# A change to a kernel

A Trainium2 kernel in Tile for eight cores. Each change is traced through the code before it is run; then its result is given, and at the end why.

## The inputs

From the reference program:

~~~python
kernel_name = 'mk_xattn_ffn_d2_seqx_r8_c124a0'
~~~

The reference program's inputs, by name, type and shape, before any split over the cores:

~~~text
x: bfloat16 [16, 128, 256]
ctx_512: bfloat16 [16, 128, 64]
L0_ffn_expert_bias: bfloat16 [8]
L0_ffn_gate_w: bfloat16 [8, 256]
L0_ffn_w1: bfloat16 [8, 128, 256]
L0_ffn_w2: bfloat16 [8, 256, 128]
L0_ffn_w3: bfloat16 [8, 128, 256]
L0_ffn_sw1: bfloat16 [128, 256]
L0_ffn_sw2: bfloat16 [256, 128]
L0_ffn_sw3: bfloat16 [128, 256]
L1_xattn_Wq: bfloat16 [256, 256]
L1_xattn_Wkv_expand: bfloat16 [512, 64]
L1_xattn_Wout: bfloat16 [256, 256]
L1_ffn_w1: bfloat16 [1024, 256]
L1_ffn_w2: bfloat16 [256, 1024]
~~~

## The kernel

This version passes the check below.

~~~python
import concourse.tile as tile
import concourse.bass as bass
from concourse import mybir
A = mybir.AluOpType
AF = mybir.ActivationFunctionType
AX = mybir.AxisListType
F32 = mybir.dt.float32
BF = mybir.dt.bfloat16
F16 = mybir.dt.float16
U32 = mybir.dt.uint32
C8 = ("core_a", "core_b", "hbm")
MAGIC = 12582912.0
NEG = -30000.0
def input_shard_spec():
    return {"x": (C8, None, None), "ctx_512": (C8, None, None)}
def kernel(tc, ins, outs):
    nc = tc.nc
    ins = {k: (v[:, :, :] if len(v.shape) == 3 else v[:, :] if len(v.shape) == 2 else v[:]) for k, v in ins.items()}
    with tc.sbuf_pool(name="sb", bufs=1) as sb, tc.psum_pool(name="ps", bufs=1) as ps:
        def T(shape, dt, name):
            return sb.tile(shape, dt, name=name)
        def P2(dt=F32):
            return ps.tile([128, 1024], F32, name="sc", tag="sc", bufs=2)
        def P1(shape, dt=F32):
            return ps.tile(shape, dt, name="m", tag="m", bufs=4)
        steps = []
        def at(t, fn):
            steps.append((t, len(steps), fn))
        dcopy = nc.vector.tensor_copy
        acopy = nc.scalar.copy
        x = [T([128, 256], BF, f"x{b}") for b in range(2)]
        ct = T([128, 2, 64], BF, "ct")
        gw = T([8, 256], BF, "gw")
        bias = T([128, 8], BF, "bias")
        wkv = T([128, 4, 64], BF, "wkv")
        f1 = T([128, 8, 256], BF, "f1")
        f2 = T([128, 2, 1024], BF, "f2")
        w1T = T([128, 2, 1024], BF, "w1T")
        w3T = T([128, 2, 1024], BF, "w3T")
        swT = T([128, 2, 2, 128], BF, "swT")
        w2T = T([128, 1, 2048], BF, "w2T")
        sw2T = T([128, 1, 256], BF, "sw2T")
        wqT = T([128, 2, 256], BF, "wqT")
        woT = T([128, 2, 256], BF, "woT")
        def loads():
            nc.sync.dma_start(out=x[0][:], in_=ins["x"][0])
            nc.scalar.dma_start(out=ct[:], in_=ins["ctx_512"].rearrange("b t d -> t b d"))
            nc.sync.dma_start(out=x[1][:], in_=ins["x"][1])
            nc.sync.dma_start(out=f1[:], in_=ins["L1_ffn_w1"].rearrange("(b p) d -> p b d", p=128))
            nc.sync.dma_start(out=f2[:], in_=ins["L1_ffn_w2"].rearrange("(b p) d -> p b d", p=128))
            nc.scalar.dma_start(out=gw[:], in_=ins["L0_ffn_gate_w"])
            nc.scalar.dma_start(out=bias[:], in_=ins["L0_ffn_expert_bias"].partition_broadcast(128))
            nc.scalar.dma_start(out=wkv[:], in_=ins["L1_xattn_Wkv_expand"].rearrange("(b p) l -> p b l", p=128))
            nc.sync.dma_start_transpose(out=w1T[:], in_=ins["L0_ffn_w1"].rearrange("e h d -> (e h) d"))
            nc.sync.dma_start_transpose(out=w3T[:], in_=ins["L0_ffn_w3"].rearrange("e h d -> (e h) d"))
            nc.sync.dma_start_transpose(out=swT[:, :, 0, :], in_=ins["L0_ffn_sw1"])
            nc.sync.dma_start_transpose(out=swT[:, :, 1, :], in_=ins["L0_ffn_sw3"])
            nc.sync.dma_start_transpose(out=w2T[:], in_=ins["L0_ffn_w2"].rearrange("e d h -> (e d) h"))
            nc.sync.dma_start_transpose(out=sw2T[:], in_=ins["L0_ffn_sw2"])
            nc.sync.dma_start_transpose(out=wqT[:], in_=ins["L1_xattn_Wq"])
            nc.sync.dma_start_transpose(out=woT[:], in_=ins["L1_xattn_Wout"])
        at(0, loads)
        idf = T([128, 128], F16, "idf")
        idb = T([128, 128], BF, "idb")
        mh = T([128, 1], F32, "mh")
        eps = T([128, 1], F32, "eps")
        wz = T([128, 1], F32, "wz")
        cm = [T([128, 4, 256], BF, f"cm{b}") for b in range(2)]
        v0 = T([128, 2, 8, 9], BF, "v0")
        v1 = T([128, 2, 16, 17], BF, "v1")
        iot = T([128, 8], F32, "iot")
        cb = T([128, 128], BF, "cb")
        def consts():
            nc.vector.memset(eps[:], 1e-5)
            nc.scalar.activation(wz[:], eps[:], AF.Ln)
            nc.scalar.activation(wz[:], wz[:], AF.Exp)
            nc.vector.memset(cm[0][:], 0.0)
            nc.vector.memset(cm[1][:], 0.0)
            nc.vector.memset(v0[:], 1.0)
            nc.gpsimd.memset(idf[:], 0.0)
            nc.gpsimd.affine_select(out=idf[:], in_=idf[:], compare_op=A.not_equal, fill=1.0, base=0, pattern=[[-1, 128]], channel_multiplier=1)
            nc.gpsimd.tensor_copy(idb[:], idf[:])
            nc.gpsimd.memset(mh[:], -0.5)
            nc.gpsimd.memset(cb[:], 0.0)
            nc.gpsimd.affine_select(out=cb[:], in_=cb[:], compare_op=A.is_ge, fill=NEG, base=0, pattern=[[1, 128]], channel_multiplier=-1)
            nc.gpsimd.iota(iot[:], pattern=[[1, 8]], base=0, channel_multiplier=0, allow_small_or_imprecise_dtypes=True)
        at(0.1, consts)
        def ln(b, xin, nm, t, mode):
            st = T([128, 6], F32, f"st{nm}{b}")
            mv = T([128, 2], F32, f"mv{nm}{b}")
            rs = T([128, 1], F32, f"rs{nm}{b}")
            ve = T([128, 1], F32, f"ve{nm}{b}")
            def stats():
                nc.vector.bn_stats(out=st[:], in_=xin)
                nc.vector.bn_aggr(out=mv[:], in_=st[:])
                if mode == "pool":
                    nc.gpsimd.tensor_tensor(out=ve[:], in0=mv[:, 1:2], in1=eps[:], op=A.add)
                    nc.gpsimd.tensor_tensor(out=rs[:], in0=ve[:], in1=mh[:], op=A.pow)
            def root():
                nc.scalar.activation(ve[:], mv[:, 1:2], AF.Ln, bias=eps[:])
                nc.scalar.activation(rs[:], ve[:], AF.Exp, scale=-0.5)
            at(t, stats)
            if mode != "pool":
                at(t + 0.5, root)
            return mv, rs
        def layernorm(b, xin, nm, t, mode):
            mv, rs = ln(b, xin, nm, t, mode)
            xn = T([128, 256], F16, f"xn{nm}{b}")
            at(t + 0.9, lambda: nc.vector.tensor_scalar(out=xn[:], in0=xin, scalar1=mv[:, 0:1], scalar2=rs[:], op0=A.subtract, op1=A.mult))
            return xn
        def transp(b, src, nm, dt, ident, t, eng, n=2, dte=0.3):
            o = T([128, n, 128], dt, f"T{nm}{b}")
            h = {}
            def pe():
                h["p"] = pt = P1([128, n, 128], dt)
                for k in range(n):
                    nc.tensor.transpose(pt[:, k, :], src[:, k * 128:(k + 1) * 128], ident[:])
            at(t, pe)
            at(t + dte, lambda: eng(o[:], h["p"][:]))
            return o
        ctv = ct[:].rearrange("p b (k d) -> p b k d", d=8)
        kT0 = [[T([128, 4, 128], BF, f"kT0{b}{t}") for t in range(2)] for b in range(2)]
        def cprep(b, t0, engs):
            def cmk():
                for g in range(4):
                    nc.gpsimd.tensor_copy(cm[b][:, g, :].rearrange("p (k g d) -> p k g d", g=4, d=8)[:, :, g, :], ctv[:, b])
            at(t0, cmk)
            for t in range(2):
                h = {}
                def pe(t=t, h=h):
                    h["p"] = pt = P1([128, 4, 128], BF)
                    for g in range(4):
                        nc.tensor.transpose(pt[:, g, :], cm[b][:, g, t * 128:(t + 1) * 128], idb[:])
                at(t0 + 0.4 + 0.3 * t, pe)
                at(t0 + 0.7 + 0.3 * t, lambda t=t, h=h: engs[t](kT0[b][t][:], h["p"][:]))
        cprep(0, 2.6, (acopy, acopy))
        cprep(1, 3.5, (dcopy, dcopy))
        def vprep():
            nc.gpsimd.tensor_copy(v0[:, :, :, 0:8], ctv)
            nc.gpsimd.memset(v1[:], 1.0)
        at(3.6, vprep)
        qT = []
        for b in range(2):
            xn = layernorm(b, x[b][:], "a", 2.5 + 0.45 * b, "act")
            qT.append(transp(b, xn, "q", F16, idf, 3.7 + 0.45 * b, dcopy))
        E0 = [[[T([128, 2, 4, 128], F16, f"E0{b}{t}{r}") for r in range(2)] for t in range(2)] for b in range(2)]
        x1 = [T([128, 256], F32, f"x1{b}") for b in range(2)]
        def attn0(b):
            h = {}
            def alloc():
                h["po"] = P1([128, 32, 9])
            def scores(t, rp):
                sc = P2()
                scv = sc[:].rearrange("p (r g q) -> p r g q", r=2, g=4)
                for g in range(4):
                    for r2 in range(2):
                        r = (rp * 2 + r2) * 32
                        nc.tensor.matmul(scv[:, r2, g, :], lhsT=kT0[b][t][r:r + 32, g, :], rhs=qT[b][r:r + 32, t, :], start=True, stop=True)
                nc.scalar.activation(E0[b][t][rp][:], scv, AF.Exp, scale=float(8 ** -0.5))
            def pv(t, rp):
                po = h["po"]
                for r2 in range(2):
                    for g in range(4):
                        kv = t * 4 + rp * 2 + r2
                        nc.tensor.matmul(po[:, kv * 4 + g, :], lhsT=E0[b][t][rp][:, r2, g, :], rhs=v0[:, b, kv, :], start=True, stop=True)
            t0 = 4.4 + 3.6 * b
            at(t0, alloc)
            for i, (t, rp) in enumerate(((0, 0), (0, 1), (1, 0), (1, 1))):
                at(t0 + 0.9 * i, lambda t=t, rp=rp: scores(t, rp))
                at(t0 + 0.9 * i + 1.35, lambda t=t, rp=rp: pv(t, rp))
            rz = T([128, 32], F32, f"rz0{b}")
            o = T([128, 32, 8], F32, f"o0{b}")
            def norm():
                po = h["po"]
                nc.vector.reciprocal(out=rz[:], in_=po[:, :, 8])
                nc.vector.tensor_tensor(out=o[:], in0=po[:, :, 0:8], in1=rz[:].unsqueeze(2).to_broadcast([128, 32, 8]), op=A.mult)
                nc.vector.tensor_tensor(out=x1[b][:], in0=o[:].rearrange("p a d -> p (a d)"), in1=x[b][:], op=A.add)
            at(t0 + 4.2, norm)
        attn0(0)
        attn0(1)
        gT = T([128, 2, 8], BF, "gT")
        bias2 = T([128, 8], F32, "bias2")
        ctT = T([64, 2, 128], BF, "ctT")
        wkvT = T([64, 4, 128], BF, "wkvT")
        pm = T([128, 2], F32, "pm")
        kT1 = T([128, 2, 2, 2, 128], BF, "kT1")
        def gprep():
            ptg = P1([128, 2, 8], BF)
            for k in range(2):
                nc.tensor.transpose(ptg[:, k, :], gw[:, k * 128:(k + 1) * 128], idb[0:8, 0:8])
            dcopy(gT[:], ptg[:])
            nc.vector.tensor_scalar_add(out=bias2[:], in0=bias[:], scalar1=0.5)
            nc.vector.tensor_reduce(out=pm[:], in_=idf[:].rearrange("p (a r c) -> p r a c", r=2, c=16), axis=AX.XY, op=A.add)
        at(5.3, gprep)
        def kv1a():
            ptc = P1([64, 2, 128], BF)
            for b in range(2):
                nc.tensor.transpose(ptc[:, b, :], ct[:, b, :], idb[:])
            dcopy(ctT[:], ptc[:])
            ptw = P1([64, 4, 128], BF)
            for j in range(4):
                nc.tensor.transpose(ptw[:, j, :], wkv[:, j, :], idb[:])
            dcopy(wkvT[:], ptw[:])
        at(5.6, kv1a)
        hk = {}
        def kv1b():
            hk["pk"] = pk = P1([128, 2, 256])
            for t in range(2):
                nc.tensor.matmul(pk[:, t, :], lhsT=wkvT[:, t, :], rhs=ctT[:].rearrange("p b k -> p (b k)"), start=True, stop=True)
            hk["pv"] = pv = P1([128, 2, 256])
            for b in range(2):
                nc.tensor.matmul(pv[:, b, :], lhsT=ctT[:, b, :], rhs=wkvT[:, 2:4, :].rearrange("p j c -> p (j c)"), start=True, stop=True)
        at(6.5, kv1b)
        def kv1c():
            for par in range(2):
                nc.vector.tensor_scalar(out=kT1[:, par].rearrange("p t b k -> p (t b k)"), in0=hk["pk"][:].rearrange("p t k -> p (t k)"), scalar1=pm[:, par:par + 1], scalar2=None, op0=A.mult)
            dcopy(v1[:, :, :, 0:16], hk["pv"][:].rearrange("p b (h d) -> p b h d", d=16))
        at(6.8, kv1c)
        def ternary(w, nblk, ncol, nm, tsum, tcmp, cmp_eng, tsub, dt_cmp):
            asum = T([128, nblk], F32, f"as{nm}")
            s = T([128, nblk], F32, f"s{nm}")
            th = T([128, nblk], F32, f"th{nm}")
            nth = T([128, nblk], F32, f"nth{nm}")
            a = T([128, nblk, ncol], BF, f"ta{nm}")
            c = T([128, nblk, ncol], BF, f"tb{nm}")
            q = T([128, nblk * ncol], BF, f"tq{nm}")
            o = T([128, 16, 128], BF, f"tT{nm}")
            hb = nblk // 2
            for i in range(2):
                at(tsum + 1.1 * i, lambda i=i: nc.vector.tensor_reduce(out=asum[:, i * hb:(i + 1) * hb], in_=w[:, i * hb:(i + 1) * hb], axis=AX.X, op=A.add, apply_absolute_value=True))
            def sc():
                nc.gpsimd.tensor_scalar(out=s[:], in0=asum[:], scalar1=1.0 / ncol, scalar2=1e-5, op0=A.mult, op1=A.max)
                nc.gpsimd.tensor_scalar(out=th[:], in0=s[:], scalar1=0.5, scalar2=None, op0=A.mult)
                nc.gpsimd.tensor_scalar(out=nth[:], in0=s[:], scalar1=-0.5, scalar2=None, op0=A.mult)
            at(tsum + 2.3, sc)
            for j in range(nblk):
                def cmp(j=j):
                    cmp_eng.tensor_scalar(out=a[:, j], in0=w[:, j], scalar1=th[:, j:j + 1], scalar2=s[:, j:j + 1], op0=A.is_gt, op1=A.mult)
                    cmp_eng.tensor_scalar(out=c[:, j], in0=w[:, j], scalar1=nth[:, j:j + 1], scalar2=s[:, j:j + 1], op0=A.is_lt, op1=A.mult)
                at(tcmp + dt_cmp * j, cmp)
            av = a[:].rearrange("p j c -> p (j c)")
            cv = c[:].rearrange("p j c -> p (j c)")
            for i in range(4):
                at(tsub + 1.0 * i, lambda i=i: nc.gpsimd.tensor_tensor(out=q[:, i * 512:(i + 1) * 512], in0=av[:, i * 512:(i + 1) * 512], in1=cv[:, i * 512:(i + 1) * 512], op=A.subtract))
            at(tsub + 4.2, lambda: nc.sync.dma_start_transpose(out=o[:], in_=q[:]))
            return o
        w1q = ternary(f1, 8, 256, "w1", 5.2, 8.0, nc.gpsimd, 14.0, 0.7)
        w2q = ternary(f2, 2, 1024, "w2", 7.4, 10.2, nc.gpsimd, 20.0, 1.8)
        w1qv = w1q[:].rearrange("p (j k) c -> p k j c", k=2)
        w2qv = w2q[:].rearrange("p (j k) c -> p k j c", k=8)
        x2 = [T([128, 256], F32, f"x2{b}") for b in range(2)]
        moe_t = (11.4, 15.2)
        def moe(b):
            tb = moe_t[b]
            xn = layernorm(b, x1[b][:], "b", tb - 2.0, ("act", "pool")[b])
            xT2 = transp(b, xn, "m", F16, idf, tb - 0.7, (acopy, dcopy)[b])
            h = {}
            th = T([128, 8], F32, f"gth{b}")
            bz = T([128, 8], F32, f"bz{b}")
            s = T([128, 8], F32, f"gs{b}")
            m8 = T([128, 8], F32, f"m8{b}")
            i8 = T([128, 8], U32, f"i8{b}")
            i8f = T([128, 8], F32, f"i8f{b}")
            s0 = T([128, 8], F32, f"s0{b}")
            s1 = T([128, 8], F32, f"s1{b}")
            sm = T([128, 8], F32, f"sm{b}")
            def gate():
                lg = P1([128, 8])
                for k in range(2):
                    nc.tensor.matmul(lg[:], lhsT=xT2[:, k, :], rhs=gT[:, k, :], start=(k == 0), stop=(k == 1))
                if b == 0:
                    nc.scalar.activation(th[:], lg[:], AF.Exp, scale=-1.0)
                    nc.vector.tensor_scalar_add(out=th[:], in0=th[:], scalar1=1.0)
                    nc.vector.reciprocal(out=s[:], in_=th[:])
                else:
                    nc.scalar.activation(th[:], lg[:], AF.Tanh, scale=0.5)
                    nc.vector.tensor_scalar(out=s[:], in0=th[:], scalar1=0.5, scalar2=0.5, op0=A.mult, op1=A.add)
                nc.vector.tensor_tensor(out=bz[:], in0=s[:], in1=bias[:], op=A.add)
                nc.vector.max(out=m8[:], in_=bz[:])
                nc.vector.max_index(out=i8[:], in_max=m8[:], in_values=bz[:])
                dcopy(i8f[:], i8[:])
                nc.vector.scalar_tensor_tensor(out=s0[:], in0=iot[:], scalar=i8f[:, 0:1], in1=s[:], op0=A.is_equal, op1=A.mult)
                nc.vector.scalar_tensor_tensor(out=s1[:], in0=iot[:], scalar=i8f[:, 1:2], in1=s[:], op0=A.is_equal, op1=A.mult)
                nc.vector.tensor_add(out=sm[:], in0=s0[:], in1=s1[:])
            at(tb, gate)
            sil = T([128, 9, 128], BF, f"sil{b}")
            z = T([128, 9, 128], BF, f"z{b}")
            zT = T([128, 9, 128], BF, f"zT{b}")
            def up(hf):
                h[hf] = sc = P2()
                h13 = sc[:].rearrange("p (j c) -> p j c", j=2)
                for j, wT in ((0, w1T), (1, w3T)):
                    for k in range(2):
                        nc.tensor.matmul(h13[:, j, :], lhsT=xT2[:, k, :], rhs=wT[:, k, hf * 512:(hf + 1) * 512], start=(k == 0), stop=(k == 1))
            def act(hf):
                h13 = h[hf][:].rearrange("p (j c) -> p j c", j=2)
                for e4 in range(4):
                    e = hf * 4 + e4
                    nc.scalar.activation(sil[:, e, :], h13[:, 0, e4 * 128:(e4 + 1) * 128], AF.Silu, scale=sm[:, e:e + 1])
                    nc.vector.scalar_tensor_tensor(out=z[:, e, :], in0=h13[:, 1, e4 * 128:(e4 + 1) * 128], scalar=sm[:, e:e + 1], in1=sil[:, e, :], op0=A.mult, op1=A.mult)
            def shared():
                h["s"] = ph = P1([128, 256])
                for k in range(2):
                    nc.tensor.matmul(ph[:], lhsT=xT2[:, k, :], rhs=swT[:, k].rearrange("p j c -> p (j c)"), start=(k == 0), stop=(k == 1))
            def shact():
                ph = h["s"]
                nc.scalar.activation(sil[:, 8, :], ph[:, 0:128], AF.Silu)
                nc.vector.tensor_tensor(out=z[:, 8, :], in0=ph[:, 128:256], in1=sil[:, 8, :], op=A.mult)
            def ztr(lo, hi):
                h[lo, hi] = pt = P1([128, hi - lo, 128], BF)
                for e in range(lo, hi):
                    nc.tensor.transpose(pt[:, e - lo, :], z[:, e, :], idb[:])
            def zev(lo, hi, eng):
                eng(zT[:, lo:hi, :], h[lo, hi][:])
            def down(lo, hi):
                if lo == 0:
                    h["y"] = P1([128, 256])
                py = h["y"]
                for e in range(lo, hi):
                    rhs = w2T[:, 0, e * 256:(e + 1) * 256] if e < 8 else sw2T[:, 0, :]
                    nc.tensor.matmul(py[:], lhsT=zT[:, e, :], rhs=rhs, start=(e == 0), stop=(e == 8))
            at(tb + 0.1, lambda: up(0))
            at(tb + 1.6, lambda: act(0))
            at(tb + 0.2, lambda: shared())
            at(tb + 0.3, lambda: up(1))
            at(tb + 2.6, shact)
            at(tb + 2.7, lambda: act(1))
            at(tb + 2.9, lambda: ztr(0, 4))
            at(tb + 3.2, lambda: zev(0, 4, dcopy))
            at(tb + 3.9, lambda: ztr(4, 9))
            at(tb + 4.2, lambda: zev(4, 9, dcopy))
            at(tb + 4.0, lambda: down(0, 4))
            at(tb + 4.5, lambda: down(4, 9))
            at(tb + 6.0, lambda: nc.vector.tensor_tensor(out=x2[b][:], in0=h["y"][:], in1=x1[b][:], op=A.add))
        moe(0)
        moe(1)
        x3 = [T([128, 256], F32, f"x3{b}") for b in range(2)]
        cb4 = cb[:].unsqueeze(1).to_broadcast([128, 4, 128])
        l1_t = (19.6, 23.4)
        def attn1(b):
            tb = l1_t[b]
            xn = layernorm(b, x2[b][:], "c", tb - 2.0, "pool")
            xT3 = transp(b, xn, "l", F16, idf, tb - 0.7, dcopy)
            h = {}
            q1 = T([128, 2, 128], BF, f"q1{b}")
            E1 = [T([128, 2, 2, 2, 128], BF, f"E1{b}{r}") for r in range(2)]
            def qproj():
                h["q"] = pq = P1([128, 2, 128])
                for t in range(2):
                    for k in range(2):
                        nc.tensor.matmul(pq[:, t, :], lhsT=wqT[:, k, t * 128:(t + 1) * 128], rhs=xT3[:, k, :], start=(k == 0), stop=(k == 1))
            at(tb, qproj)
            at(tb + 0.4, lambda: dcopy(q1[:], h["q"][:]))
            def mask(rp):
                h[rp] = sc = P2()
                for r2 in range(2):
                    nc.tensor.matmul(sc[:, r2 * 512:(r2 + 1) * 512].rearrange("p (a q) -> p a q", a=4), lhsT=idb[:], rhs=cb4, start=True, stop=False)
            def scores(rp):
                scv = h[rp][:].rearrange("p (r t j q) -> p r t j q", r=2, t=2, j=2)
                for t in range(2):
                    for j in range(2):
                        for r2 in range(2):
                            r = (rp * 2 + r2) * 32
                            nc.tensor.matmul(scv[:, r2, t, j, :], lhsT=kT1[r:r + 32, j, t, b, :], rhs=q1[r:r + 32, t, :], start=False, stop=(t == 1 and j == 1))
                nc.scalar.activation(E1[rp][:], scv, AF.Exp, scale=0.25)
            def pv(rp):
                if rp == 0:
                    h["po"] = P1([128, 16, 17])
                po = h["po"]
                for r2 in range(2):
                    for t in range(2):
                        for j in range(2):
                            hd = t * 8 + (rp * 2 + r2) * 2 + j
                            nc.tensor.matmul(po[:, hd, :], lhsT=E1[rp][:, r2, t, j, :], rhs=v1[:, b, hd, :], start=True, stop=True)
            at(tb - 1.5, lambda: mask(0))
            at(tb - 0.65, lambda: mask(1))
            at(tb + 0.9, lambda: scores(0))
            at(tb + 1.3, lambda: scores(1))
            at(tb + 2.2, lambda: pv(0))
            at(tb + 3.0, lambda: pv(1))
            rz = T([128, 16], F32, f"rz1{b}")
            o = T([128, 16, 16], BF, f"o1{b}")
            def norm():
                po = h["po"]
                nc.vector.reciprocal(out=rz[:], in_=po[:, :, 16])
                nc.vector.tensor_tensor(out=o[:], in0=po[:, :, 0:16], in1=rz[:].unsqueeze(2).to_broadcast([128, 16, 16]), op=A.mult)
            at(tb + 3.4, norm)
            oT = transp(b, o[:].rearrange("p a d -> p (a d)"), "o", BF, idb, tb + 4.2, dcopy)
            def wout():
                h["w"] = pw = P1([128, 256])
                for k in range(2):
                    nc.tensor.matmul(pw[:], lhsT=oT[:, k, :], rhs=woT[:, k, :], start=(k == 0), stop=(k == 1))
            at(tb + 4.8, wout)
            at(tb + 5.4, lambda: nc.vector.tensor_tensor(out=x3[b][:], in0=h["w"][:], in1=x2[b][:], op=A.add))
        attn1(0)
        attn1(1)
        mine = [T([128, 256], BF, f"mine{b}") for b in range(2)]
        every = [T([128, 8, 256], BF, f"every{b}") for b in range(2)]
        ff_t = (27.8, 31.6)
        SH = 1536.0
        def ffn(b):
            tb = ff_t[b]
            mv, rs = ln(b, x3[b][:], "d", tb - 2.7, "pool")
            xc = T([128, 256], F32, f"xc{b}")
            mx = T([128, 1], F32, f"mx{b}")
            am = T([128, 1], F32, f"am{b}")
            ra = T([128, 1], F32, f"ra{b}")
            qs = T([128, 1], F32, f"qs{b}")
            stok = T([128, 1], F32, f"stok{b}")
            xi = T([128, 256], F16, f"xi{b}")
            def q1():
                nc.vector.tensor_scalar(out=xc[:], in0=x3[b][:], scalar1=mv[:, 0:1], scalar2=None, op0=A.subtract)
                nc.vector.tensor_reduce(out=mx[:], in_=xc[:], axis=AX.X, op=A.max, apply_absolute_value=True)
                nc.vector.tensor_scalar(out=am[:], in0=mx[:], scalar1=rs[:], scalar2=1e-5, op0=A.mult, op1=A.max)
                nc.vector.reciprocal(out=ra[:], in_=am[:])
                nc.vector.tensor_scalar(out=qs[:], in0=ra[:], scalar1=rs[:], scalar2=127.0, op0=A.mult, op1=A.mult)
                nc.vector.tensor_scalar(out=xi[:], in0=xc[:], scalar1=qs[:], scalar2=SH, op0=A.mult, op1=A.add)
                nc.vector.tensor_scalar(out=stok[:], in0=am[:], scalar1=1.0 / 127.0, scalar2=None, op0=A.mult)
            at(tb - 2.0, q1)
            def unshift(o, i):
                nc.vector.tensor_scalar(out=o, in0=i, scalar1=SH, scalar2=127.0, op0=A.subtract, op1=A.min)
            xiT = transp(b, xi, "f", F16, idf, tb - 0.6, unshift)
            h = {}
            def up():
                h["h"] = sc = P2()
                for c in range(2):
                    for k in range(2):
                        nc.tensor.matmul(sc[:, c * 512:(c + 1) * 512].rearrange("p (j c) -> p j c", j=4), lhsT=xiT[:, k, :], rhs=w1qv[:, k, c * 4:(c + 1) * 4, :], start=(k == 0), stop=(k == 1))
            at(tb, up)
            g = T([128, 2, 512], F32, f"g{b}")
            mg = T([128, 2], F32, f"mg{b}")
            def gelu():
                for c in range(2):
                    nc.scalar.activation(g[:, c], h["h"][:, c * 512:(c + 1) * 512], AF.Gelu_apprx_tanh, scale=stok[:])
                    nc.vector.tensor_reduce(out=mg[:, c:c + 1], in_=g[:, c], axis=AX.X, op=A.max, apply_absolute_value=True)
            at(tb + 1.0, gelu)
            am2 = T([128, 1], F32, f"am2{b}")
            ra2 = T([128, 1], F32, f"ra2{b}")
            q2 = T([128, 1], F32, f"q2{b}")
            st2 = T([128, 1], F32, f"st2{b}")
            gi = T([128, 2, 512], F16, f"gi{b}")
            def quant():
                nc.vector.tensor_scalar(out=am2[:], in0=mg[:, 0:1], scalar1=mg[:, 1:2], scalar2=1e-5, op0=A.max, op1=A.max)
                nc.vector.reciprocal(out=ra2[:], in_=am2[:])
                nc.vector.tensor_scalar(out=q2[:], in0=ra2[:], scalar1=127.0, scalar2=None, op0=A.mult)
                nc.vector.tensor_scalar(out=gi[:, 0], in0=g[:, 0], scalar1=q2[:], scalar2=SH, op0=A.mult, op1=A.add)
                nc.vector.tensor_scalar(out=gi[:, 1], in0=g[:, 1], scalar1=q2[:], scalar2=SH, op0=A.mult, op1=A.add)
                nc.vector.tensor_scalar(out=st2[:], in0=am2[:], scalar1=1.0 / 127.0, scalar2=None, op0=A.mult)
            at(tb + 2.8, quant)
            giT = []
            for c in range(2):
                giT.append(transp(f"{b}{c}", gi[:, c, :], "g", F16, idf, tb + 3.9 + 0.35 * c, unshift, n=4))
            def down(c):
                if c == 0:
                    h["y"] = P1([128, 256])
                py = h["y"]
                for k in range(4):
                    nc.tensor.matmul(py[:].rearrange("p (j c) -> p j c", j=2), lhsT=giT[c][:, k, :], rhs=w2qv[:, c * 4 + k], start=(c + k == 0), stop=(c == 1 and k == 3))
            at(tb + 4.6, lambda: down(0))
            at(tb + 5.2, lambda: down(1))
            at(tb + 6.2, lambda: nc.vector.scalar_tensor_tensor(out=mine[b][:], in0=h["y"][:], scalar=st2[:], in1=x3[b][:], op0=A.mult, op1=A.add))
        ffn(0)
        ffn(1)
        ET = mybir.EngineType
        with tc.manual_schedule(engines={ET.PE, ET.Activation, ET.DVE, ET.Pool, ET.SP}):
            for _, _, fn in sorted(steps, key=lambda s: s[:2]):
                fn()
            with tc.collective(replica_groups=[list(range(8))], shared_outs=[every[0][:], every[1][:]], sems=2) as cc:
                incs = [cc.remote_dma_broadcast_einops(every[b][:], mine[b][:], remote_sem=cc.sems[b], repeat="R p f -> S p R f") for b in range(2)]
                for b in range(2):
                    cc.wait_inc(cc.sems[b], incs[b], acquire=[every[b][:]])
            ov = outs[0].rearrange("(r b) t d -> b t r d", b=2)
            for b in range(2):
                nc.sync.dma_start(out=ov[b], in_=every[b][:])
~~~

## The check

Each version is built for the chip and then run in the instruction-level simulator with its race detector on. The run must end, and the outputs must be finite and agree with the reference within bounds. A version can fail by a data race, a semaphore race, a deadlock, NaN or inf, wrong values, a read of memory that it has not written, or a refusal by the build. The simulator fills memory that was never written with NaN and refuses most reads of bytes that still belong to an earlier tile. Tile gives a tile its slot at its first write; tiles of one tag take their slots in the order in which the code first writes them, while other ready work may be reordered; a deadlock over slots is found when the kernel is built.

## Change 1, to the kernel above

~~~diff
--- before.py
+++ after.py
@@ -19,10 +19,13 @@
     with tc.sbuf_pool(name="sb", bufs=1) as sb, tc.psum_pool(name="ps", bufs=1) as ps:
         def T(shape, dt, name):
             return sb.tile(shape, dt, name=name)
-        def P2(dt=F32):
-            return ps.tile([128, 1024], F32, name="sc", tag="sc", bufs=2)
+        def PA():
+            return ps.tile([128, 512], F32, name="pa", tag="pa", bufs=4)
+        def PO(shape):
+            return ps.tile(shape, F32, name="po", tag="po", bufs=2)
         def P1(shape, dt=F32):
-            return ps.tile(shape, dt, name="m", tag="m", bufs=4)
+            return ps.tile(shape, dt, name="m", tag="m", bufs=2)
+        SH = 1536.0
         steps = []
         def at(t, fn):
             steps.append((t, len(steps), fn))
@@ -72,8 +75,7 @@
         cb = T([128, 128], BF, "cb")
         def consts():
             nc.vector.memset(eps[:], 1e-5)
-            nc.scalar.activation(wz[:], eps[:], AF.Ln)
-            nc.scalar.activation(wz[:], wz[:], AF.Exp)
+            nc.scalar.activation(wz[:], eps[:], AF.Exp)
             nc.vector.memset(cm[0][:], 0.0)
             nc.vector.memset(cm[1][:], 0.0)
             nc.vector.memset(v0[:], 1.0)
@@ -85,7 +87,7 @@
             nc.gpsimd.affine_select(out=cb[:], in_=cb[:], compare_op=A.is_ge, fill=NEG, base=0, pattern=[[1, 128]], channel_multiplier=-1)
             nc.gpsimd.iota(iot[:], pattern=[[1, 8]], base=0, channel_multiplier=0, allow_small_or_imprecise_dtypes=True)
         at(0.1, consts)
-        def ln(b, xin, nm, t, mode):
+        def ln(b, xin, nm, t):
             st = T([128, 6], F32, f"st{nm}{b}")
             mv = T([128, 2], F32, f"mv{nm}{b}")
             rs = T([128, 1], F32, f"rs{nm}{b}")
@@ -93,20 +95,14 @@
             def stats():
                 nc.vector.bn_stats(out=st[:], in_=xin)
                 nc.vector.bn_aggr(out=mv[:], in_=st[:])
-                if mode == "pool":
-                    nc.gpsimd.tensor_tensor(out=ve[:], in0=mv[:, 1:2], in1=eps[:], op=A.add)
-                    nc.gpsimd.tensor_tensor(out=rs[:], in0=ve[:], in1=mh[:], op=A.pow)
-            def root():
-                nc.scalar.activation(ve[:], mv[:, 1:2], AF.Ln, bias=eps[:])
-                nc.scalar.activation(rs[:], ve[:], AF.Exp, scale=-0.5)
+                nc.gpsimd.tensor_tensor(out=ve[:], in0=mv[:, 1:2], in1=eps[:], op=A.add)
+                nc.gpsimd.tensor_tensor(out=rs[:], in0=ve[:], in1=mh[:], op=A.pow)
             at(t, stats)
-            if mode != "pool":
-                at(t + 0.5, root)
             return mv, rs
-        def layernorm(b, xin, nm, t, mode):
-            mv, rs = ln(b, xin, nm, t, mode)
+        def layernorm(b, xin, nm, t):
+            mv, rs = ln(b, xin, nm, t)
             xn = T([128, 256], F16, f"xn{nm}{b}")
-            at(t + 0.9, lambda: nc.vector.tensor_scalar(out=xn[:], in0=xin, scalar1=mv[:, 0:1], scalar2=rs[:], op0=A.subtract, op1=A.mult))
+            at(t + 1.0, lambda: nc.vector.tensor_scalar(out=xn[:], in0=xin, scalar1=mv[:, 0:1], scalar2=rs[:], op0=A.subtract, op1=A.mult))
             return xn
         def transp(b, src, nm, dt, ident, t, eng, n=2, dte=0.3):
             o = T([128, n, 128], dt, f"T{nm}{b}")
@@ -141,33 +137,34 @@
         at(3.6, vprep)
         qT = []
         for b in range(2):
-            xn = layernorm(b, x[b][:], "a", 2.5 + 0.45 * b, "act")
+            xn = layernorm(b, x[b][:], "a", 2.3 + 0.45 * b)
             qT.append(transp(b, xn, "q", F16, idf, 3.7 + 0.45 * b, dcopy))
-        E0 = [[[T([128, 2, 4, 128], F16, f"E0{b}{t}{r}") for r in range(2)] for t in range(2)] for b in range(2)]
+        E0 = [[[T([128, 4, 128], F16, f"E0{b}{t}{r}") for r in range(4)] for t in range(2)] for b in range(2)]
         x1 = [T([128, 256], F32, f"x1{b}") for b in range(2)]
+        l0_t = (4.6, 8.6)
         def attn0(b):
             h = {}
             def alloc():
-                h["po"] = P1([128, 32, 9])
+                h["po"] = PO([128, 32, 9])
             def scores(t, rp):
-                sc = P2()
-                scv = sc[:].rearrange("p (r g q) -> p r g q", r=2, g=4)
+                sc = [PA() for _ in range(2)]
                 for g in range(4):
                     for r2 in range(2):
                         r = (rp * 2 + r2) * 32
-                        nc.tensor.matmul(scv[:, r2, g, :], lhsT=kT0[b][t][r:r + 32, g, :], rhs=qT[b][r:r + 32, t, :], start=True, stop=True)
-                nc.scalar.activation(E0[b][t][rp][:], scv, AF.Exp, scale=float(8 ** -0.5))
-            def pv(t, rp):
+                        nc.tensor.matmul(sc[r2][:, g * 128:(g + 1) * 128], lhsT=kT0[b][t][r:r + 32, g, :], rhs=qT[b][r:r + 32, t, :], start=True, stop=True)
+                for r2 in range(2):
+                    nc.scalar.activation(E0[b][t][rp * 2 + r2][:].rearrange("p g q -> p (g q)"), sc[r2][:], AF.Exp, scale=float(8 ** -0.5))
+            def pv(t, r):
                 po = h["po"]
-                for r2 in range(2):
-                    for g in range(4):
-                        kv = t * 4 + rp * 2 + r2
-                        nc.tensor.matmul(po[:, kv * 4 + g, :], lhsT=E0[b][t][rp][:, r2, g, :], rhs=v0[:, b, kv, :], start=True, stop=True)
-            t0 = 4.4 + 3.6 * b
+                kv = t * 4 + r
+                for g in range(4):
+                    nc.tensor.matmul(po[:, kv * 4 + g, :], lhsT=E0[b][t][r][:, g, :], rhs=v0[:, b, kv, :], start=True, stop=True)
+            t0 = l0_t[b]
             at(t0, alloc)
             for i, (t, rp) in enumerate(((0, 0), (0, 1), (1, 0), (1, 1))):
-                at(t0 + 0.9 * i, lambda t=t, rp=rp: scores(t, rp))
-                at(t0 + 0.9 * i + 1.35, lambda t=t, rp=rp: pv(t, rp))
+                at(t0 + 0.96 * i, lambda t=t, rp=rp: scores(t, rp))
+                at(t0 + 0.96 * i + 1.4, lambda t=t, rp=rp: pv(t, rp * 2))
+                at(t0 + 0.96 * i + 1.8, lambda t=t, rp=rp: pv(t, rp * 2 + 1))
             rz = T([128, 32], F32, f"rz0{b}")
             o = T([128, 32, 8], F32, f"o0{b}")
             def norm():
@@ -175,7 +172,7 @@
                 nc.vector.reciprocal(out=rz[:], in_=po[:, :, 8])
                 nc.vector.tensor_tensor(out=o[:], in0=po[:, :, 0:8], in1=rz[:].unsqueeze(2).to_broadcast([128, 32, 8]), op=A.mult)
                 nc.vector.tensor_tensor(out=x1[b][:], in0=o[:].rearrange("p a d -> p (a d)"), in1=x[b][:], op=A.add)
-            at(t0 + 4.2, norm)
+            at(t0 + 5.0, norm)
         attn0(0)
         attn0(1)
         gT = T([128, 2, 8], BF, "gT")
@@ -216,191 +213,172 @@
                 nc.vector.tensor_scalar(out=kT1[:, par].rearrange("p t b k -> p (t b k)"), in0=hk["pk"][:].rearrange("p t k -> p (t k)"), scalar1=pm[:, par:par + 1], scalar2=None, op0=A.mult)
             dcopy(v1[:, :, :, 0:16], hk["pv"][:].rearrange("p b (h d) -> p b h d", d=16))
         at(6.8, kv1c)
-        def ternary(w, nblk, ncol, nm, tsum, tcmp, cmp_eng, tsub, dt_cmp):
+        def ternary(w, nblk, ncol, nm, t0, dt):
             asum = T([128, nblk], F32, f"as{nm}")
             s = T([128, nblk], F32, f"s{nm}")
-            th = T([128, nblk], F32, f"th{nm}")
-            nth = T([128, nblk], F32, f"nth{nm}")
-            a = T([128, nblk, ncol], BF, f"ta{nm}")
-            c = T([128, nblk, ncol], BF, f"tb{nm}")
-            q = T([128, nblk * ncol], BF, f"tq{nm}")
+            r = T([128, nblk], F32, f"r{nm}")
+            a = T([128, nblk, ncol], F16, f"ta{nm}")
+            q = T([128, nblk, ncol], BF, f"tq{nm}")
             o = T([128, 16, 128], BF, f"tT{nm}")
             hb = nblk // 2
             for i in range(2):
-                at(tsum + 1.1 * i, lambda i=i: nc.vector.tensor_reduce(out=asum[:, i * hb:(i + 1) * hb], in_=w[:, i * hb:(i + 1) * hb], axis=AX.X, op=A.add, apply_absolute_value=True))
+                at(t0[0] + 1.15 * i, lambda i=i: nc.vector.tensor_reduce(out=asum[:, i * hb:(i + 1) * hb], in_=w[:, i * hb:(i + 1) * hb], axis=AX.X, op=A.add, apply_absolute_value=True))
             def sc():
-                nc.gpsimd.tensor_scalar(out=s[:], in0=asum[:], scalar1=1.0 / ncol, scalar2=1e-5, op0=A.mult, op1=A.max)
-                nc.gpsimd.tensor_scalar(out=th[:], in0=s[:], scalar1=0.5, scalar2=None, op0=A.mult)
-                nc.gpsimd.tensor_scalar(out=nth[:], in0=s[:], scalar1=-0.5, scalar2=None, op0=A.mult)
-            at(tsum + 2.3, sc)
+                nc.vector.tensor_scalar(out=s[:], in0=asum[:], scalar1=1.0 / ncol, scalar2=1e-5, op0=A.mult, op1=A.max)
+                nc.vector.reciprocal(out=r[:], in_=s[:])
+            at(t0[0] + 2.3, sc)
             for j in range(nblk):
-                def cmp(j=j):
-                    cmp_eng.tensor_scalar(out=a[:, j], in0=w[:, j], scalar1=th[:, j:j + 1], scalar2=s[:, j:j + 1], op0=A.is_gt, op1=A.mult)
-                    cmp_eng.tensor_scalar(out=c[:, j], in0=w[:, j], scalar1=nth[:, j:j + 1], scalar2=s[:, j:j + 1], op0=A.is_lt, op1=A.mult)
-                at(tcmp + dt_cmp * j, cmp)
-            av = a[:].rearrange("p j c -> p (j c)")
-            cv = c[:].rearrange("p j c -> p (j c)")
-            for i in range(4):
-                at(tsub + 1.0 * i, lambda i=i: nc.gpsimd.tensor_tensor(out=q[:, i * 512:(i + 1) * 512], in0=av[:, i * 512:(i + 1) * 512], in1=cv[:, i * 512:(i + 1) * 512], op=A.subtract))
-            at(tsub + 4.2, lambda: nc.sync.dma_start_transpose(out=o[:], in_=q[:]))
+                at(t0[1] + dt * j, lambda j=j: nc.vector.tensor_scalar(out=a[:, j], in0=w[:, j], scalar1=r[:, j:j + 1], scalar2=SH, op0=A.mult, op1=A.add))
+            for i in range(2):
+                at(t0[2] + 0.35 * i, lambda i=i: nc.vector.tensor_scalar(out=a[:, i * hb:(i + 1) * hb], in0=a[:, i * hb:(i + 1) * hb], scalar1=SH - 1.0, scalar2=SH + 1.0, op0=A.max, op1=A.min))
+            for j in range(nblk):
+                at(t0[3] + dt * j, lambda j=j: nc.vector.tensor_scalar(out=q[:, j], in0=a[:, j], scalar1=SH, scalar2=s[:, j:j + 1], op0=A.subtract, op1=A.mult))
+            at(t0[3] + dt * nblk, lambda: nc.sync.dma_start_transpose(out=o[:], in_=q[:].rearrange("p j c -> p (j c)")))
             return o
-        w1q = ternary(f1, 8, 256, "w1", 5.2, 8.0, nc.gpsimd, 14.0, 0.7)
-        w2q = ternary(f2, 2, 1024, "w2", 7.4, 10.2, nc.gpsimd, 20.0, 1.8)
+        w1q = ternary(f1, 8, 256, "w1", (5.2, 7.6, 9.8, 11.6), 0.2)
+        w2q = ternary(f2, 2, 1024, "w2", (14.0, 17.0, 18.0, 18.8), 0.4)
         w1qv = w1q[:].rearrange("p (j k) c -> p k j c", k=2)
         w2qv = w2q[:].rearrange("p (j k) c -> p k j c", k=8)
         x2 = [T([128, 256], F32, f"x2{b}") for b in range(2)]
-        moe_t = (11.4, 15.2)
+        moe_t = (12.4, 16.55)
         def moe(b):
             tb = moe_t[b]
-            xn = layernorm(b, x1[b][:], "b", tb - 2.0, ("act", "pool")[b])
-            xT2 = transp(b, xn, "m", F16, idf, tb - 0.7, (acopy, dcopy)[b])
+            xn = layernorm(b, x1[b][:], "b", tb - 2.0)
+            xT2 = transp(b, xn, "m", F16, idf, tb - 0.6, dcopy)
             h = {}
             th = T([128, 8], F32, f"gth{b}")
             bz = T([128, 8], F32, f"bz{b}")
             s = T([128, 8], F32, f"gs{b}")
             m8 = T([128, 8], F32, f"m8{b}")
-            i8 = T([128, 8], U32, f"i8{b}")
-            i8f = T([128, 8], F32, f"i8f{b}")
-            s0 = T([128, 8], F32, f"s0{b}")
-            s1 = T([128, 8], F32, f"s1{b}")
+            mt = T([128, 8], F32, f"mt{b}")
+            br = T([128, 8], F32, f"br{b}")
             sm = T([128, 8], F32, f"sm{b}")
+            at(4.0, lambda: nc.gpsimd.memset(mt[:], -3.0e38))
             def gate():
                 lg = P1([128, 8])
                 for k in range(2):
                     nc.tensor.matmul(lg[:], lhsT=xT2[:, k, :], rhs=gT[:, k, :], start=(k == 0), stop=(k == 1))
-                if b == 0:
-                    nc.scalar.activation(th[:], lg[:], AF.Exp, scale=-1.0)
-                    nc.vector.tensor_scalar_add(out=th[:], in0=th[:], scalar1=1.0)
-                    nc.vector.reciprocal(out=s[:], in_=th[:])
-                else:
-                    nc.scalar.activation(th[:], lg[:], AF.Tanh, scale=0.5)
-                    nc.vector.tensor_scalar(out=s[:], in0=th[:], scalar1=0.5, scalar2=0.5, op0=A.mult, op1=A.add)
+                nc.scalar.activation(th[:], lg[:], AF.Tanh, scale=0.5)
+            at(tb, gate)
+            def top2():
+                nc.vector.tensor_scalar(out=s[:], in0=th[:], scalar1=0.5, scalar2=0.5, op0=A.mult, op1=A.add)
                 nc.vector.tensor_tensor(out=bz[:], in0=s[:], in1=bias[:], op=A.add)
                 nc.vector.max(out=m8[:], in_=bz[:])
-                nc.vector.max_index(out=i8[:], in_max=m8[:], in_values=bz[:])
-                dcopy(i8f[:], i8[:])
-                nc.vector.scalar_tensor_tensor(out=s0[:], in0=iot[:], scalar=i8f[:, 0:1], in1=s[:], op0=A.is_equal, op1=A.mult)
-                nc.vector.scalar_tensor_tensor(out=s1[:], in0=iot[:], scalar=i8f[:, 1:2], in1=s[:], op0=A.is_equal, op1=A.mult)
-                nc.vector.tensor_add(out=sm[:], in0=s0[:], in1=s1[:])
-            at(tb, gate)
-            sil = T([128, 9, 128], BF, f"sil{b}")
+                dcopy(mt[:, 0:2], m8[:, 0:2])
+                nc.vector.match_replace(out=br[:], in_to_replace=mt[:], in_values=bz[:], imm_value=-1.0e30)
+                nc.vector.scalar_tensor_tensor(out=sm[:], in0=br[:], scalar=-1.0e29, in1=s[:], op0=A.is_lt, op1=A.mult)
+            at(tb + 0.5, top2)
+            sil = [T([128, 128], BF, f"sil{b}{e}") for e in range(9)]
             z = T([128, 9, 128], BF, f"z{b}")
             zT = T([128, 9, 128], BF, f"zT{b}")
-            def up(hf):
-                h[hf] = sc = P2()
-                h13 = sc[:].rearrange("p (j c) -> p j c", j=2)
-                for j, wT in ((0, w1T), (1, w3T)):
-                    for k in range(2):
-                        nc.tensor.matmul(h13[:, j, :], lhsT=xT2[:, k, :], rhs=wT[:, k, hf * 512:(hf + 1) * 512], start=(k == 0), stop=(k == 1))
-            def act(hf):
-                h13 = h[hf][:].rearrange("p (j c) -> p j c", j=2)
-                for e4 in range(4):
-                    e = hf * 4 + e4
-                    nc.scalar.activation(sil[:, e, :], h13[:, 0, e4 * 128:(e4 + 1) * 128], AF.Silu, scale=sm[:, e:e + 1])
-                    nc.vector.scalar_tensor_tensor(out=z[:, e, :], in0=h13[:, 1, e4 * 128:(e4 + 1) * 128], scalar=sm[:, e:e + 1], in1=sil[:, e, :], op0=A.mult, op1=A.mult)
+            def up(j, hf):
+                h[j, hf] = hp = PA()
+                wT = (w1T, w3T)[j]
+                for k in range(2):
+                    nc.tensor.matmul(hp[:], lhsT=xT2[:, k, :], rhs=wT[:, k, hf * 512:(hf + 1) * 512], start=(k == 0), stop=(k == 1))
+            def silu(e):
+                nc.scalar.activation(sil[e][:], h[0, e // 4][:, e % 4 * 128:(e % 4 + 1) * 128], AF.Silu, scale=sm[:, e:e + 1])
+            def gatemul(e):
+                nc.vector.scalar_tensor_tensor(out=z[:, e, :], in0=h[1, e // 4][:, e % 4 * 128:(e % 4 + 1) * 128], scalar=sm[:, e:e + 1], in1=sil[e][:], op0=A.mult, op1=A.mult)
             def shared():
-                h["s"] = ph = P1([128, 256])
+                h["s"] = ph = PA()
                 for k in range(2):
-                    nc.tensor.matmul(ph[:], lhsT=xT2[:, k, :], rhs=swT[:, k].rearrange("p j c -> p (j c)"), start=(k == 0), stop=(k == 1))
-            def shact():
-                ph = h["s"]
-                nc.scalar.activation(sil[:, 8, :], ph[:, 0:128], AF.Silu)
-                nc.vector.tensor_tensor(out=z[:, 8, :], in0=ph[:, 128:256], in1=sil[:, 8, :], op=A.mult)
+                    nc.tensor.matmul(ph[:, 0:256], lhsT=xT2[:, k, :], rhs=swT[:, k].rearrange("p j c -> p (j c)"), start=(k == 0), stop=(k == 1))
             def ztr(lo, hi):
-                h[lo, hi] = pt = P1([128, hi - lo, 128], BF)
+                h["z", lo] = pt = P1([128, hi - lo, 128], BF)
                 for e in range(lo, hi):
                     nc.tensor.transpose(pt[:, e - lo, :], z[:, e, :], idb[:])
-            def zev(lo, hi, eng):
-                eng(zT[:, lo:hi, :], h[lo, hi][:])
             def down(lo, hi):
                 if lo == 0:
-                    h["y"] = P1([128, 256])
+                    h["y"] = PO([128, 256])
                 py = h["y"]
                 for e in range(lo, hi):
                     rhs = w2T[:, 0, e * 256:(e + 1) * 256] if e < 8 else sw2T[:, 0, :]
                     nc.tensor.matmul(py[:], lhsT=zT[:, e, :], rhs=rhs, start=(e == 0), stop=(e == 8))
-            at(tb + 0.1, lambda: up(0))
-            at(tb + 1.6, lambda: act(0))
-            at(tb + 0.2, lambda: shared())
-            at(tb + 0.3, lambda: up(1))
-            at(tb + 2.6, shact)
-            at(tb + 2.7, lambda: act(1))
-            at(tb + 2.9, lambda: ztr(0, 4))
-            at(tb + 3.2, lambda: zev(0, 4, dcopy))
-            at(tb + 3.9, lambda: ztr(4, 9))
-            at(tb + 4.2, lambda: zev(4, 9, dcopy))
-            at(tb + 4.0, lambda: down(0, 4))
-            at(tb + 4.5, lambda: down(4, 9))
-            at(tb + 6.0, lambda: nc.vector.tensor_tensor(out=x2[b][:], in0=h["y"][:], in1=x1[b][:], op=A.add))
+            at(tb + 0.05, lambda: up(0, 0))
+            at(tb + 0.9, lambda: up(1, 0))
+            at(tb + 1.8, lambda: up(0, 1))
+            at(tb + 2.7, lambda: up(1, 1))
+            at(tb + 3.0, shared)
+            for e in range(8):
+                at(tb + 1.8 + 0.25 * e, lambda e=e: silu(e))
+                at(tb + 2.2 + 0.25 * e, lambda e=e: gatemul(e))
+            at(tb + 3.9, lambda: nc.scalar.activation(sil[8][:], h["s"][:, 0:128], AF.Silu))
+            at(tb + 4.3, lambda: nc.vector.tensor_tensor(out=z[:, 8, :], in0=h["s"][:, 128:256], in1=sil[8][:], op=A.mult))
+            at(tb + 3.3, lambda: ztr(0, 4))
+            at(tb + 3.7, lambda: dcopy(zT[:, 0:4, :], h["z", 0][:]))
+            at(tb + 4.4, lambda: down(0, 4))
+            at(tb + 4.5, lambda: ztr(4, 9))
+            at(tb + 4.9, lambda: dcopy(zT[:, 4:9, :], h["z", 4][:]))
+            at(tb + 5.3, lambda: down(4, 9))
+            at(tb + 6.5, lambda: nc.vector.tensor_tensor(out=x2[b][:], in0=h["y"][:], in1=x1[b][:], op=A.add))
         moe(0)
         moe(1)
         x3 = [T([128, 256], F32, f"x3{b}") for b in range(2)]
         cb4 = cb[:].unsqueeze(1).to_broadcast([128, 4, 128])
-        l1_t = (19.6, 23.4)
+        l1_t = (21.0, 25.0)
         def attn1(b):
             tb = l1_t[b]
-            xn = layernorm(b, x2[b][:], "c", tb - 2.0, "pool")
-            xT3 = transp(b, xn, "l", F16, idf, tb - 0.7, dcopy)
+            xn = layernorm(b, x2[b][:], "c", tb - 2.0)
+            xT3 = transp(b, xn, "l", F16, idf, tb - 0.6, dcopy)
             h = {}
             q1 = T([128, 2, 128], BF, f"q1{b}")
-            E1 = [T([128, 2, 2, 2, 128], BF, f"E1{b}{r}") for r in range(2)]
+            E1 = [T([128, 2, 2, 128], BF, f"E1{b}{r}") for r in range(4)]
             def qproj():
                 h["q"] = pq = P1([128, 2, 128])
                 for t in range(2):
                     for k in range(2):
                         nc.tensor.matmul(pq[:, t, :], lhsT=wqT[:, k, t * 128:(t + 1) * 128], rhs=xT3[:, k, :], start=(k == 0), stop=(k == 1))
             at(tb, qproj)
-            at(tb + 0.4, lambda: dcopy(q1[:], h["q"][:]))
-            def mask(rp):
-                h[rp] = sc = P2()
-                for r2 in range(2):
-                    nc.tensor.matmul(sc[:, r2 * 512:(r2 + 1) * 512].rearrange("p (a q) -> p a q", a=4), lhsT=idb[:], rhs=cb4, start=True, stop=False)
+            at(tb + 0.5, lambda: dcopy(q1[:], h["q"][:]))
+            def mask(r):
+                h[r] = sc = PA()
+                nc.tensor.matmul(sc[:].rearrange("p (a q) -> p a q", a=4), lhsT=idb[:], rhs=cb4, start=True, stop=False)
             def scores(rp):
-                scv = h[rp][:].rearrange("p (r t j q) -> p r t j q", r=2, t=2, j=2)
                 for t in range(2):
                     for j in range(2):
                         for r2 in range(2):
                             r = (rp * 2 + r2) * 32
-                            nc.tensor.matmul(scv[:, r2, t, j, :], lhsT=kT1[r:r + 32, j, t, b, :], rhs=q1[r:r + 32, t, :], start=False, stop=(t == 1 and j == 1))
-                nc.scalar.activation(E1[rp][:], scv, AF.Exp, scale=0.25)
-            def pv(rp):
-                if rp == 0:
-                    h["po"] = P1([128, 16, 17])
+                            scv = h[rp * 2 + r2][:].rearrange("p (t j q) -> p t j q", t=2, j=2)
+                            nc.tensor.matmul(scv[:, t, j, :], lhsT=kT1[r:r + 32, j, t, b, :], rhs=q1[r:r + 32, t, :], start=False, stop=(t == 1 and j == 1))
+            def ex(r):
+                nc.scalar.activation(E1[r][:].rearrange("p t j q -> p (t j q)"), h[r][:], AF.Exp, scale=0.25)
+            def pv(r):
+                if r == 0:
+                    h["po"] = PO([128, 16, 17])
                 po = h["po"]
-                for r2 in range(2):
-                    for t in range(2):
-                        for j in range(2):
-                            hd = t * 8 + (rp * 2 + r2) * 2 + j
-                            nc.tensor.matmul(po[:, hd, :], lhsT=E1[rp][:, r2, t, j, :], rhs=v1[:, b, hd, :], start=True, stop=True)
-            at(tb - 1.5, lambda: mask(0))
-            at(tb - 0.65, lambda: mask(1))
-            at(tb + 0.9, lambda: scores(0))
+                for t in range(2):
+                    for j in range(2):
+                        hd = t * 8 + r * 2 + j
+                        nc.tensor.matmul(po[:, hd, :], lhsT=E1[r][:, t, j, :], rhs=v1[:, b, hd, :], start=True, stop=True)
+            for r in range(4):
+                at(tb + 0.1 + 0.05 * r, lambda r=r: mask(r))
+                at(tb + 1.5 + 0.48 * r, lambda r=r: ex(r))
+                at(tb + 2.1 + 0.48 * r, lambda r=r: pv(r))
+            at(tb + 1.0, lambda: scores(0))
             at(tb + 1.3, lambda: scores(1))
-            at(tb + 2.2, lambda: pv(0))
-            at(tb + 3.0, lambda: pv(1))
             rz = T([128, 16], F32, f"rz1{b}")
             o = T([128, 16, 16], BF, f"o1{b}")
             def norm():
                 po = h["po"]
                 nc.vector.reciprocal(out=rz[:], in_=po[:, :, 16])
                 nc.vector.tensor_tensor(out=o[:], in0=po[:, :, 0:16], in1=rz[:].unsqueeze(2).to_broadcast([128, 16, 16]), op=A.mult)
-            at(tb + 3.4, norm)
-            oT = transp(b, o[:].rearrange("p a d -> p (a d)"), "o", BF, idb, tb + 4.2, dcopy)
+            at(tb + 3.8, norm)
+            oT = transp(b, o[:].rearrange("p a d -> p (a d)"), "o", BF, idb, tb + 4.5, dcopy, dte=0.4)
             def wout():
                 h["w"] = pw = P1([128, 256])
                 for k in range(2):
                     nc.tensor.matmul(pw[:], lhsT=oT[:, k, :], rhs=woT[:, k, :], start=(k == 0), stop=(k == 1))
-            at(tb + 4.8, wout)
-            at(tb + 5.4, lambda: nc.vector.tensor_tensor(out=x3[b][:], in0=h["w"][:], in1=x2[b][:], op=A.add))
+            at(tb + 5.2, wout)
+            at(tb + 5.7, lambda: nc.vector.tensor_tensor(out=x3[b][:], in0=h["w"][:], in1=x2[b][:], op=A.add))
         attn1(0)
         attn1(1)
         mine = [T([128, 256], BF, f"mine{b}") for b in range(2)]
         every = [T([128, 8, 256], BF, f"every{b}") for b in range(2)]
-        ff_t = (27.8, 31.6)
-        SH = 1536.0
+        ff_t = (29.0, 33.0)
         def ffn(b):
             tb = ff_t[b]
-            mv, rs = ln(b, x3[b][:], "d", tb - 2.7, "pool")
+            mv, rs = ln(b, x3[b][:], "d", tb - 2.6)
             xc = T([128, 256], F32, f"xc{b}")
             mx = T([128, 1], F32, f"mx{b}")
             am = T([128, 1], F32, f"am{b}")
@@ -422,16 +400,16 @@
             xiT = transp(b, xi, "f", F16, idf, tb - 0.6, unshift)
             h = {}
             def up():
-                h["h"] = sc = P2()
                 for c in range(2):
+                    h[c] = sc = PA()
                     for k in range(2):
-                        nc.tensor.matmul(sc[:, c * 512:(c + 1) * 512].rearrange("p (j c) -> p j c", j=4), lhsT=xiT[:, k, :], rhs=w1qv[:, k, c * 4:(c + 1) * 4, :], start=(k == 0), stop=(k == 1))
+                        nc.tensor.matmul(sc[:].rearrange("p (j c) -> p j c", j=4), lhsT=xiT[:, k, :], rhs=w1qv[:, k, c * 4:(c + 1) * 4, :], start=(k == 0), stop=(k == 1))
             at(tb, up)
             g = T([128, 2, 512], F32, f"g{b}")
             mg = T([128, 2], F32, f"mg{b}")
             def gelu():
                 for c in range(2):
-                    nc.scalar.activation(g[:, c], h["h"][:, c * 512:(c + 1) * 512], AF.Gelu_apprx_tanh, scale=stok[:])
+                    nc.scalar.activation(g[:, c], h[c][:], AF.Gelu_apprx_tanh, scale=stok[:])
                     nc.vector.tensor_reduce(out=mg[:, c:c + 1], in_=g[:, c], axis=AX.X, op=A.max, apply_absolute_value=True)
             at(tb + 1.0, gelu)
             am2 = T([128, 1], F32, f"am2{b}")
@@ -452,7 +430,7 @@
                 giT.append(transp(f"{b}{c}", gi[:, c, :], "g", F16, idf, tb + 3.9 + 0.35 * c, unshift, n=4))
             def down(c):
                 if c == 0:
-                    h["y"] = P1([128, 256])
+                    h["y"] = PO([128, 256])
                 py = h["y"]
                 for k in range(4):
                     nc.tensor.matmul(py[:].rearrange("p (j c) -> p j c", j=2), lhsT=giT[c][:, k, :], rhs=w2qv[:, c * 4 + k], start=(c + k == 0), stop=(c == 1 and k == 3))
~~~

### Trace

1. The diff, hunk by hunk.
   - Pools: `P2` ([128,1024], 2 slots) gives way to `PA` ([128,512] F32, tag "pa", 4) and `PO` (tag "po", 2). Tag "m" falls from 4 to 2 slots. `SH` moves up.
   - `consts`: the Ln warm-up is dropped.
   - `ln`/`layernorm`: always the Pool `pow` form; the normalising op moves from t+0.9 to t+1.0.
   - `attn0`: scores in two `PA` tiles, eight [128,4,128] E0 tiles per b, `po` in `PO`, `norm` at t0+5.0, `l0_t = (4.6, 8.6)`.
   - `ternary`: compare pairs become shift rounding on DVE, with `a` now F16.
   - `moe`: `match_replace` selection, split `up`/`silu`/`gatemul`, `moe_t = (12.4, 16.55)`, final add at tb+6.5.
   - `attn1`: four `PA` masks, per-r `ex` and `pv`, `l1_t = (21.0, 25.0)`, x3 add at tb+5.7.
   - `ffn`: `PA` for up, `PO` for y, `ln` at tb-2.6, `ff_t = (29.0, 33.0)`.

2. PSUM space. A `PA` tile is 512 × 4 = 2048 B, one bank, so 4 banks. The largest `PO` tile is 32 × 9 × 4 = 1152 B, so 2 banks. The largest "m" tiles are `pk` and `pv` at 2 × 256 × 4 = 2048 B, so 2 banks. The sum is 8 banks, exactly the 8 that the Trainium skill's PSUM page gives. It fits.

3. Can tag "m" with 2 slots lock up early? Code order by time key: c00 at 3.0, c01 at 3.3, q0 at 3.7, c10 at 3.9, q1 at 4.15, c11 at 4.2. Evacuations: c00 3.3, c01 3.6, q0 4.0, c10 4.2, q1 4.45, c11 4.5. At 4.15 c10 and q1 are live. At 4.2 c11 needs c10's slot, and c10's copy needs only earlier PE work. `kv1b` holds `pk` and `pv` from 6.5 to 6.8, and no "m" tile is written in between. No cycle here.

4. Tag "m" later. moe0's `ztr(0,4)` is at 15.7 with its copy at 16.1; moe1's transpose is at 15.95 with its copy at 16.25; the moe1 gate is at 16.55. attn1(0)'s `qproj` (21.0, read 21.5) overlaps moe1's `ztr(4,9)` (21.05, read 21.45). At most two are live.

5. `PA` and `PO` slots. moe0's fifth `PA` tile is `shared` at 15.4; it follows `silu(3)` at 14.95, the last read of `h[0,0]`. The masks at 21.1 to 21.25 follow moe1's last reads, `gatemul(7)` at 20.5 and the shared product at 20.85. `po` of attn0 runs 4.6 to 9.6 and 8.6 to 13.6; `y` of moe0 starts at 16.8. Two slots suffice.

6. `attn0` order. `pv` of the last trip is at t0+2.88+1.8 = t0+4.68, before `norm` at t0+5.0. x1[0] is therefore written at 9.6 and x1[1] at 13.6. The `moe` statistics read them at 10.4 and 14.55. Writes come first.

7. `ternary` order. w1: `sc` at 7.5, rounding from 7.6 to 9.0, clamps at 9.8 and 10.15, `q` from 11.6. w2: `sc` at 16.3, rounding at 17.0 and 17.4, clamps at 18.0 and 18.35, `q` at 18.8 and 19.2. F16 near 1536 has spacing 1, so the store rounds to whole steps and the clamp gives -1, 0 or 1. Consistent with the earlier threshold of half of `s`.

8. `moe` inside. `mt` is set at 4.0, then columns 0:2 are overwritten with the top two; the others hold -3.0e38, which no `bz` value equals. `top2` is at tb+0.5 and `silu(0)` at tb+1.8. `gatemul(3)` at tb+2.95 precedes `ztr(0,4)` at tb+3.3; z[8] at tb+4.3 precedes `ztr(4,9)` at tb+4.5. No unwritten read inside the block.

9. Block boundary moe → attn1, where both sets of times changed. The writer is `at(tb + 6.5, lambda: nc.vector.tensor_tensor(out=x2[b][:], ...))`. The reader is `layernorm(b, x2[b][:], "c", tb - 2.0)`, whose `stats` issues `nc.vector.bn_stats(out=st[:], in_=xin)`.
   - b=0: write at 12.4+6.5 = 18.9, read at 21.0-2.0 = 19.0. Write first.
   - b=1: write at 16.55+6.5 = 23.05, read at 25.0-2.0 = 23.0. Read first.

10. Does anything put the b=1 pair back in order? The steps run through `for _, _, fn in sorted(steps, key=lambda s: s[:2]): fn()`, so the key 23.0 issues before 23.05. Both instructions are on DVE, one of the engines named in `manual_schedule`. Dependencies come from the access history, and at 23.0 x2[1] has none: its only writer is the add at 23.05, and its tile name is unique in an SBUF pool with `bufs=1`. Tracking can make the later write wait for the read; it cannot make the read wait for a write not yet issued. A slot is also given at the first write, so the tile has none when it is read. In the old times the write was 15.2+6.0 = 21.2 and the read 23.4-2.0 = 21.4.

11. Boundary attn1 → ffn. x3[0] is written at 21.0+5.7 = 26.7, while `ln(b, x3[b][:], "d", tb - 2.6)` reads it at 29.0-2.6 = 26.4. x3[1] is written at 30.7 and read at 30.4. Both are again read before their only write. The old times were 25.0 against 25.1 and 28.8 against 28.9.

12. Remaining places. In `attn1`, the last `pv` at tb+3.54 precedes `norm` at tb+3.8, and `mask` at tb+0.1 precedes `scores` at tb+1.0. In `ffn`, `up` at tb follows the `unshift` copy at tb-0.3. These hold.

13. Weighing. Slots, banks and arithmetic close. Three reads of tiles before their first write do not: x2[1] at 23.0, x3[0] at 26.4, x3[1] at 30.4. They follow from the sort keys and hold on every schedule. The first met should be `bn_stats` on x2[1], as a read of memory never written. NaN reaching an output would be only its consequence if the read were let through. The forecast is failure by a read of unwritten memory.

Verdict before the run: it reads memory that it has not written, or goes out of bounds (chance of passing: 4 in 100).

### Result

The version read memory that it had not written, or went out of bounds.

~~~text
concourse.bass_interp.WorkerFailure: Worker process crashed during simulation: 1 (exit code 1), 2 (exit code 1), 3 (exit code 1), 4 (exit code 1), 5 (exit code 1), 6 (exit code 1), 7 (exit code 1), 8 (exit code 1)
Worker 1 raised RuntimeError: Attempt to read data for sbuf tensor x21_183 (id: 89) accessed memory that's uninitialized
(The other workers' errors are in this exception's `raised`, and on stderr.)
~~~

## Trying a fix

Steps 9 and 10 found it: the message's x21_183 is `x2[1]`, read at 23.0 and written at 23.05. Step 11 found the same slip for both `x3` tiles. Each closing add must sort before its statistics and after its matmuls; moving the adds leaves the schedule tables alone.

~~~diff
--- before.py
+++ after.py
@@ -312,5 +312,5 @@
             at(tb + 4.9, lambda: dcopy(zT[:, 4:9, :], h["z", 4][:]))
             at(tb + 5.3, lambda: down(4, 9))
-            at(tb + 6.5, lambda: nc.vector.tensor_tensor(out=x2[b][:], in0=h["y"][:], in1=x1[b][:], op=A.add))
+            at(tb + 6.4, lambda: nc.vector.tensor_tensor(out=x2[b][:], in0=h["y"][:], in1=x1[b][:], op=A.add))
         moe(0)
         moe(1)
@@ -371,5 +371,5 @@
                     nc.tensor.matmul(pw[:], lhsT=oT[:, k, :], rhs=woT[:, k, :], start=(k == 0), stop=(k == 1))
             at(tb + 5.2, wout)
-            at(tb + 5.7, lambda: nc.vector.tensor_tensor(out=x3[b][:], in0=h["w"][:], in1=x2[b][:], op=A.add))
+            at(tb + 5.35, lambda: nc.vector.tensor_tensor(out=x3[b][:], in0=h["w"][:], in1=x2[b][:], op=A.add))
         attn1(0)
         attn1(1)
~~~

The adds fall at 18.8 and 22.95 for `x2`, read at 19.0 and 23.0, and at 26.35 and 30.35 for `x3`, read at 26.4 and 30.4. Each still follows `down(4, 9)` or `wout`. PSUM tiles are released earlier in the order, so no new slot cycle appears. What remains is a hidden fault in values, from the F16 rounding near half steps or from `match_replace`. Both look sound, so a pass is likely. Chance of passing: 88 in 100.

The patched version passed the check.

The run confirms that both kinds of add now sort before their statistics, and that the outputs, with the F16 rounding and `match_replace`, agree within bounds; the patched version was not run on a chip. The patch cures the fault and gives up no part of the change. The gaps for `x2[1]` and both `x3` tiles are only 0.05; raising `l1_t` and `ff_t` would be another place to mend. Neither hunk was tested alone.

## Why change 1 failed

The sort keys are the program order, by `sorted(steps, key=lambda s: s[:2])`, and tracking can hold a later write behind an earlier read, never the reverse. Before the change the old offsets and base times left the writer first at each boundary, at `x3` by 0.1.

A chip would be harmed too (not run): the statistics would be computed from whatever SBUF held, since the add is issued later.

The trace in hindsight. The forecast was right, and by the true cause. Steps 9 and 10 decided it, and they hold. Step 11's recount holds as well, though the first run stopped before it reached the two `x3` tiles.

Step 5 counts `po` from its `alloc` at 4.6 and 8.6; the slot is taken only at the first `pv`, at 6.0 and 10.0, so the spans are shorter and its conclusion stands.

The first run reached the simulator, so the build had found no deadlock over slots, `PO` included, but it compared no values. The patched version keeps the pools, the arithmetic and the base times of the change and passes. That supports steps 2 to 8 in the simulator, with only the two closing adds moved earlier.

To carry over. Where a kernel's program order comes from sorted time keys, recompute writer and first-reader keys across every block boundary whenever a base time or an offset on either side changes. A read keyed before its only write is not put back in order by dependency tracking.
